# A change to a kernel

A Trainium2 kernel in Tile for eight cores. Each change is traced through the code before it is run; then its result is given, and at the end why.

## The inputs

From the reference program:

~~~python
kernel_name = 'mk_rec_standalone_d1_rec_r8_d2d4fa'
_drawn_inputs = setup_float32
def setup_float32(seed: int=0):
    np.random.seed(seed)
    _w = jnp.asarray
    def _rec_inputs():
        import jax
        import jax.numpy as jnp
        _rk = jax.random.key(0)
        r_x = -0.000292821 + 1.00034 * jax.random.normal(jax.random.fold_in(_rk, 1), (512, 64, 64), jnp.float32)
        return r_x
    r_x = _rec_inputs()
    def _L0_rec_setup():
        import jax, jax.numpy as jnp
        import numpy as np
        B, F, D = (1024, 64, 64)
        key = jax.random.key(0)
        ks = jax.random.split(key, 7)
        return {'x': jax.random.normal(ks[0], (B, F, D), dtype=jnp.float32), 'W1': jax.random.normal(ks[1], (F, F * F), dtype=jnp.float32) * 0.02, 'b1': jax.random.normal(ks[2], (F,), dtype=jnp.float32) * 0.02, 'W2': jax.random.normal(ks[3], (F, F * F), dtype=jnp.float32) * 0.02, 'b2': jax.random.normal(ks[4], (F,), dtype=jnp.float32) * 0.02, 'Wfc': jax.random.normal(ks[5], (1, 2 * F), dtype=jnp.float32) * 0.02, 'bfc': jax.random.normal(ks[6], (1,), dtype=jnp.float32) * 0.02}
    _L0_rec_all = _L0_rec_setup()
    _L0_rec_in = {k: v for k, v in _L0_rec_all.items() if k in ('W1', 'b1', 'W2', 'b2', 'Wfc', 'bfc')}
    del _L0_rec_all
    return {'r_x': r_x, 'L0_rec_W1': _L0_rec_in['W1'], 'L0_rec_b1': _L0_rec_in['b1'], 'L0_rec_W2': _L0_rec_in['W2'], 'L0_rec_b2': _L0_rec_in['b2'], 'L0_rec_Wfc': _L0_rec_in['Wfc'], 'L0_rec_bfc': _L0_rec_in['bfc']}
def setup_float32(seed=0):
    import zlib
    import numpy as np
    out = dict(_drawn_inputs(seed))
    spreads = {}
    factors = {'L0_rec_b2': 4.598}
    for name, (base, spread) in spreads.items():
        noise = np.random.default_rng([zlib.crc32(name.encode()), seed]).standard_normal(out[name].shape)
        drawn = base * np.exp(spread * noise) if base else spread * noise
        out[name] = jnp.asarray(drawn.astype(out[name].dtype))
    for name, factor in factors.items():
        out[name] = (out[name] * factor).astype(out[name].dtype)
    return out
def setup_inputs():
    return {k: jnp.asarray(v).astype(jnp.bfloat16) for k, v in setup_float32(0).items()}
~~~

## The kernel

This version passes the check below.

~~~python
import contextlib
import ml_dtypes
import numpy as np
import concourse.bass as bass
import concourse.tile as tile
from concourse import mybir
BF = mybir.dt.bfloat16
F32 = mybir.dt.float32
AF = mybir.ActivationFunctionType
ALU = mybir.AluOpType
ET = mybir.EngineType
CHUNKS = ([(k // 2, 128 * k, 128) for k in range(4)] + [(k, 256 * k, 256) for k in range(2, 7)]
          + [(7, 1792, 128), (7, 1920, 128)])
NCH = len(CHUNKS)
C4 = 1024
DIRECT0 = 2
POOL_TILES = (2, 2, 2, 2)
BATCH_A = ((0, 1), (2, 3))
BATCH_C = ((1, 2), (3, 0))
BATCH_D = ((0, 2), (1, 3))
def input_shard_spec():
    return {"r_x": (("core_a", "core_b", "hbm"), None, None)}
def off_rows(c, cp, a2):
    return [(16 * c + 8 * a2 + r, 16 * cp + q) for q in range(16) for r in range(8)]
def within_rows(grp, part):
    o = 32 * grp
    if part == 0:
        return [(o + 16 * c + u, o + 16 * c + 8 + v) for c in range(2) for u in range(8) for v in range(8)]
    rows = [(o + 16 * c + 8 * h + u, o + 16 * c + 8 * h + 4 + v)
            for h in range(2) for c in range(2) for u in range(4) for v in range(4)]
    rows += [(o + 16 * c + 4 * m + u, o + 16 * c + 4 * m + 2 + v)
             for u in range(2) for c in range(2) for m in range(4) for v in range(2)]
    rows += [(o + 2 * m, o + 2 * m + 1) for m in range(16)]
    return rows + [None] * 16
def tiles():
    ts = [off_rows(*BATCH_A[g], a2) for g in range(2) for a2 in range(2)]
    ts += [within_rows(g, p) for g in range(2) for p in range(2)]
    ts += [off_rows(*BATCH_C[g], a2) for g in range(2) for a2 in range(2)]
    ts += [off_rows(*BATCH_D[g], a2) for g in range(2) for a2 in range(2)]
    return ts
def constants():
    ts = tiles()
    sel4 = np.zeros((4, 32, 4, 128), np.float32)
    sel2 = np.zeros((2, 64, 8, 128), np.float32)
    selt = np.zeros((128, 16, 64), np.float32)
    for t, rows in enumerate(ts):
        for m, pr in enumerate(rows):
            for i in pr or ():
                selt[m, t, i] = -1.0
                if t >= 8:
                    sel2[:, i, t - 8, m] = 1.0
                else:
                    grp, kind = (t // 2) % 2, 2 * (t // 4) + t % 2
                    sel4[grp::2, i - 32 * grp, kind, m] = 1.0
    bf = ml_dtypes.bfloat16
    ident = np.concatenate([np.eye(64), np.eye(64)], 0)
    return (sel4.reshape(128, 4, 128).astype(bf), sel2.reshape(128, 8, 128).astype(bf),
            selt.astype(bf), ident.astype(bf))
def kernel(tc, ins, outs):
    nc = tc.nc
    x, W1, b1, W2, b2, Wfc, bfc = (ins[k] for k in (
        "r_x", "L0_rec_W1", "L0_rec_b1", "L0_rec_W2", "L0_rec_b2", "L0_rec_Wfc", "L0_rec_bfc"))
    out = outs[0]
    sel4_d, sel2_d, selt_d, id_d = (
        nc.inline_tensor(v, name=n) for v, n in zip(constants(), ("sel4_c", "sel2_c", "selt_c", "id_c")))
    with contextlib.ExitStack() as es:
        cp = es.enter_context(tc.sbuf_pool(name="const", bufs=1))
        xp = es.enter_context(tc.sbuf_pool(name="xp", bufs=4))
        hp = es.enter_context(tc.sbuf_pool(name="hp", bufs=3))
        zp = es.enter_context(tc.sbuf_pool(name="zp", bufs=4))
        zsp = es.enter_context(tc.sbuf_pool(name="zsp", bufs=8))
        dp = es.enter_context(tc.tile_pool(name="dp", bufs=1, space=bass.MemoryType.DRAM))
        accp = es.enter_context(tc.psum_pool(name="accp", bufs=1))
        sqp = es.enter_context(tc.psum_pool(name="sqp", bufs=3))
        es.enter_context(tc.manual_schedule(engines={ET.PE, ET.Activation, ET.DVE, ET.Pool, ET.SP}))
        xs = cp.tile([128, 2048], BF, name="xs")
        xs2 = cp.tile([128, 2048 - C4], BF, name="xs2")
        xh = cp.tile([128, 2, 2, 2048], BF, name="xh")
        sel4 = cp.tile([128, 4, 128], BF, name="sel4")
        sel2 = cp.tile([128, 8, 128], BF, name="sel2")
        selt = cp.tile([128, 16, 64], BF, name="selt")
        ident = cp.tile([128, 64], BF, name="ident")
        wn = cp.tile([128, 4096], BF, name="wn")
        wp1 = cp.tile([64, 16, 128], BF, name="wp1")
        wdg = cp.tile([64, 64], BF, name="wdg")
        wp2 = cp.tile([128, 4096], BF, name="wp2")
        w1t = cp.tile([128, 16, 64], BF, name="w1t")
        w1d = cp.tile([128, 4, 64], BF, name="w1d")
        w2t = cp.tile([128, 32, 64], BF, name="w2t")
        wsq = cp.tile([128, 2, 2, 64], BF, name="wsq")
        bias = cp.tile([128, 2], BF, name="bias")
        wf = cp.tile([64, 1], BF, name="wf")
        wf2 = cp.tile([128, 1], BF, name="wf2")
        wfp = cp.tile([64, 15], BF, name="wfp")
        wfp2 = cp.tile([128, 2, 15], BF, name="wfp2")
        bfct = cp.tile([8, 1], BF, name="bfct")
        y = cp.tile([8, 8], F32, name="y")
        mine = cp.tile([8, 8], BF, name="mine")
        every = cp.tile([8, 8, 8], BF, name="every")
        h1 = [cp.tile([64, 2 * n], BF, name=f"h1_{k}") for k, (_, _, n) in enumerate(CHUNKS)]
        h2 = [cp.tile([128, n], BF, name=f"h2_{k}") for k, (_, _, n) in enumerate(CHUNKS)]
        scr = [dp.tile([8, 8, 2, n], BF, name=f"scr{k}") for k, (_, _, n) in enumerate(CHUNKS)]
        xv = x[:, :, :].rearrange("(g b) i d -> g i b d", g=2)
        def load_xs(eng, c0, n):
            for g in range(2):
                eng.dma_start(xs[64 * g:64 * g + 64, c0:c0 + n].rearrange("i (b d) -> i b d", d=64),
                              xv[g, :, c0 // 64:(c0 + n) // 64, :])
        def store_scr(k):
            _, c0, n = CHUNKS[k]
            for g in range(2):
                nc.sync.dma_start(scr[k][:, :, g, :].rearrange("r a n -> a r n"), xs[64 * g:64 * g + 64, c0:c0 + n])
        X = [None] * NCH
        H = [None] * NCH
        def load_x(k):
            n = CHUNKS[k][2]
            X[k] = xp.tile([128, 8, 2 * n], BF, name="X")
            src = scr[k][:, :, :, :].rearrange("r a g n -> r (a g n)").unsqueeze(0).to_broadcast([16, 8, 16 * n])
            nc.sync.dma_start(X[k][:].rearrange("p a n -> p (a n)"), src)
        def load_xh(c0, c1, eng=nc.sync):
            n = c1 - c0
            for b in range(2):
                for g in range(2):
                    p0 = 64 * g + 16 * (b + 2)
                    eng.dma_start(xh[:, b, g, c0:c0 + n], xs[p0:p0 + 16, c0:c0 + n].unsqueeze(1).to_broadcast([16, 8, n]))
        def twice(ap):
            return ap.unsqueeze(0).to_broadcast([2] + list(ap.shape))
        def load_xs2(c0, n):
            for g in range(2):
                for d, s, m in ((0, 16, 48), (48, 0, 16)):
                    nc.sync.dma_start(xs2[64 * g + d:64 * g + d + m, c0:c0 + n],
                                      xs[64 * g + s:64 * g + s + m, C4 + c0:C4 + c0 + n])
        nc.sync.dma_start(wn[0:64, :], W1[:, :])
        load_xs(nc.sync, 0, 256)
        nc.sync.dma_start(wn[64:128, :], W2[:, :])
        load_xs(nc.sync, 256, 256)
        for k in range(2):
            store_scr(k)
        load_x(0)
        for k in range(2, 4):
            store_scr(k)
        nc.gpsimd.dma_start(sel4[:], sel4_d[:, :, :])
        nc.gpsimd.dma_start(ident[:], id_d[:, :])
        nc.gpsimd.dma_start(sel2[:], sel2_d[:, :, :])
        nc.gpsimd.dma_start(selt[:], selt_d[:, :, :])
        nc.gpsimd.dma_start(bias[:, 0:1], twice(b1[:].unsqueeze(1)))
        nc.vector.memset(wp1[:, 4:8, :], 0.0)
        nc.vector.memset(wsq[:], 0.0)
        nc.vector.memset(wfp[:], 0.0)
        nc.vector.memset(wfp2[:], 0.0)
        def flat(base, dims):
            ap = wn[0:64, 0:1]
            return bass.AP(tensor=ap.tensor, offset=ap.offset + base, ap=[list(ap.ap[0])] + [[s, n] for s, n in dims])
        def padd(eng, t, lo, i0, j0, di, dj, shape):
            n = int(np.prod(shape))
            o_ = wp1[:, t:, :].rearrange("o t m -> o (t m)")[:, lo:lo + n]
            nm = "abc"[:len(shape)]
            o_ = o_.rearrange(f"o ({' '.join(nm)}) -> o {' '.join(nm)}", **dict(zip(nm, shape)))
            d1 = [(64 * i + j, s) for i, j, s in zip(di, dj, shape)]
            d2 = [(64 * j + i, s) for i, j, s in zip(di, dj, shape)]
            eng.tensor_tensor(o_, flat(64 * i0 + j0, d1), flat(64 * j0 + i0, d2), op=ALU.add)
        def sym_off(eng, t0, pairs):
            for n_, (c, cp_) in enumerate(pairs):
                padd(eng, t0 + 2 * n_, 0, 16 * c, 16 * cp_, (8, 0, 1), (0, 1, 0), (2, 16, 8))
        def sym_within(eng, g):
            o = 32 * g
            padd(eng, 4 + 2 * g, 0, o, o + 8, (16, 1, 0), (16, 0, 1), (2, 8, 8))
            for h in range(2):
                padd(eng, 5 + 2 * g, 32 * h, o + 8 * h, o + 8 * h + 4, (16, 1, 0), (16, 0, 1), (2, 4, 4))
            for u in range(2):
                padd(eng, 5 + 2 * g, 64 + 16 * u, o + u, o + 2, (16, 4, 0), (16, 4, 1), (2, 4, 2))
            padd(eng, 5 + 2 * g, 96, o, o + 1, (2,), (2,), (16,))
        W1P = []
        def prep_w1(half):
            if not half:
                W1P.append(accp.tile([128, 16, 64], BF, name="acc2"))
            ps = W1P[0]
            for t in range(8 * half, 8 * half + 8):
                nc.tensor.transpose(ps[:, t, :], wp1[:, t, :], ident[0:64, :])
            nc.vector.tensor_scalar(w1t[:, 8 * half:8 * half + 8, :], ps[:, 8 * half:8 * half + 8, :], 0.5, None, op0=ALU.mult)
        def prep_wsq():
            ps = accp.tile([128, 512], F32, name="acc2")
            cps = [[ps[64 * g:64 * g + 64, 64 * v:64 * v + 64] for g in range(2)] for v in range(2)]
            for g in range(2):
                nc.tensor.matmul(cps[1][g], lhsT=wdg[:], rhs=ident[0:64, :], start=True, stop=False)
            for t in range(16):
                for g in range(2):
                    nc.tensor.matmul(cps[1][g], lhsT=selt[:, t, :], rhs=w1t[:, t, :], start=False, stop=(t == 15))
            for t in range(12, 16):
                for g in range(2):
                    nc.tensor.matmul(cps[0][g], lhsT=selt[:, t, :], rhs=w1t[:, t, :], start=(t == 12), stop=(t == 15))
            for g in range(2):
                nc.vector.tensor_copy(wsq[64 * g:64 * g + 64, 1, g, :], cps[1][g])
            return cps
        def prep_wsq0(cps):
            for g in range(2):
                nc.vector.tensor_tensor(wsq[64 * g:64 * g + 64, 0, g, :], wsq[64 * g:64 * g + 64, 1, g, :], cps[0][g],
                                        op=ALU.subtract)
            nc.vector.tensor_scalar(w1d[:], w1t[:, 12:16, :], 2.0, None, op0=ALU.mult)
        def prep_w2_perm(eng, b):
            v2 = wn[64:128, :].rearrange("o (a r b q) -> o a b q r", r=8, a=8, q=16, b=4)
            eng.tensor_copy(
                wp2[64:128, 1024 * b:1024 * b + 1024].rearrange("o (a q r) -> o a q r", a=8, q=16), v2[:, :, b])
        def prep_w2_t(half):
            ps = accp.tile([128, 16, 64], BF, name="acc2")
            for n_ in range(16):
                tt = 16 * half + n_
                nc.tensor.transpose(ps[:, n_, :], wp2[64:128, tt * 128:(tt + 1) * 128], ident[64:128, :])
            nc.vector.tensor_copy(w2t[:, 16 * half:16 * half + 16, :], ps[:])
        acc1 = [None] * NCH
        acc2 = [None] * NCH
        PS, ZS, XQ, ZD, Z = {}, {}, {}, {}, {}
        def adds(k, bt):
            _, c0, n = CHUNKS[k]
            PS[k, bt] = [sqp.tile([128, 2, 512], F32, name="sq") for _ in range(2)]
            for t2 in range(2):
                if bt < 2 or (bt == 2 and c0 >= C4):
                    src = xs[:, c0:c0 + n] if bt < 2 else xs2[:, c0 - C4:c0 - C4 + n]
                    for g in range(2):
                        for grp in range(2):
                            p0 = 64 * g + 32 * grp
                            nc.tensor.matmul(PS[k, bt][g][:, grp, t2 * n:(t2 + 1) * n],
                                             lhsT=sel4[p0:p0 + 32, 2 * (bt % 2) + t2, :], rhs=src[p0:p0 + 32, :],
                                             start=True, stop=True, tile_position=(p0, 0))
                else:
                    for grp in range(2):
                        for g in range(2):
                            nc.tensor.matmul(PS[k, bt][g][:, grp, t2 * n:(t2 + 1) * n],
                                             lhsT=sel2[64 * g:64 * g + 64, 4 * (bt - 2) + 2 * grp + t2, :],
                                             rhs=xs[64 * g:64 * g + 64, c0:c0 + n], start=True, stop=True)
        def squares(k, bt):
            n = CHUNKS[k][2]
            ZS[k, bt] = [zsp.tile([128, 2, 2 * n], BF, name="zs") for _ in range(2)]
            for g in range(2):
                nc.scalar.activation(ZS[k, bt][g][:], PS[k, bt][g][:, :, 0:2 * n], AF.Square)
        def contr1(k, bt):
            n = CHUNKS[k][2]
            if bt == 0:
                acc1[k] = accp.tile([128, 512], F32, name="acc1")
            for grp in range(2):
                for t2 in range(2):
                    for g in range(2):
                        nc.tensor.matmul(acc1[k][64 * g:64 * g + 64, 0:n], lhsT=w1t[:, 4 * bt + 2 * grp + t2, :],
                                         rhs=ZS[k, bt][g][:, grp, t2 * n:(t2 + 1) * n],
                                         start=(bt == 0 and grp == 0 and t2 == 0),
                                         stop=(bt == 3 and grp == 1 and t2 == 1))
        def xsquare(k):
            _, c0, n = CHUNKS[k]
            XQ[k] = zsp.tile([128, n], BF, name="xq", bufs=3)
            nc.vector.tensor_tensor(XQ[k][:], xs[:, c0:c0 + n], xs[:, c0:c0 + n], op=ALU.mult)
        def contr_sq(k):
            n = CHUNKS[k][2]
            v = 0 if k >= DIRECT0 else 1
            for g in range(2):
                nc.tensor.matmul(acc1[k][64 * g:64 * g + 64, 0:n], lhsT=wsq[:, v, g, :], rhs=XQ[k][:],
                                 start=False, stop=False)
        def direct(k):
            _, c0, n = CHUNKS[k]
            ZD[k] = zsp.tile([128, 4, 2, n], BF, name="zdir", bufs=2)
            for grp, (c, cp_) in enumerate(BATCH_D):
                nc.vector.tensor_tensor(
                    ZD[k][:, 2 * grp:2 * grp + 2], X[k][:, 2 * c:2 * c + 2].rearrange("p a (g n) -> p a g n", g=2),
                    xh[:, cp_ - 2, :, c0:c0 + n].unsqueeze(1).to_broadcast([128, 2, 2, n]), op=ALU.mult)
        def contr_dir(k):
            n = CHUNKS[k][2]
            for t in range(4):
                for g in range(2):
                    nc.tensor.matmul(acc1[k][64 * g:64 * g + 64, 0:n], lhsT=w1d[:, t, :], rhs=ZD[k][:, t, g, :],
                                     start=False, stop=(t == 3))
        def evac(l, k):
            n = CHUNKS[k][2]
            if l == 0:
                for g in range(2):
                    nc.scalar.activation(h1[k][:, g * n:(g + 1) * n], acc1[k][64 * g:64 * g + 64, 0:n], AF.Relu,
                                         bias=bias[64 * g:64 * g + 64, 0:1])
            else:
                nc.scalar.activation(h2[k][:], acc2[k][:, 0:n], AF.Relu, bias=bias[:, 1:2])
        def load_h(k):
            n = CHUNKS[k][2]
            H[k] = hp.tile([128, 4, 2 * n], BF, name="H")
            for b in range(4):
                nc.sync.dma_start(H[k][:, b, :], h1[k][16 * b:16 * b + 16, :].unsqueeze(1).to_broadcast([16, 8, 2 * n]))
        def products(k, b):
            n = CHUNKS[k][2]
            npl = POOL_TILES[b]
            nd = 8 - npl
            zd = zp.tile([128, 8, 2 * n], BF, name="zd")
            zg = zp.tile([128, 2, 2 * n], BF, name="zg")
            Z[k, b] = (zd, zg)
            h = H[k][:, b, :].unsqueeze(1)
            nc.gpsimd.tensor_tensor(zg[:, 0:npl], X[k][:, nd:8], h.to_broadcast([128, npl, 2 * n]), op=ALU.mult)
            nc.vector.tensor_tensor(zd[:, 0:nd], X[k][:, 0:nd], h.to_broadcast([128, nd, 2 * n]), op=ALU.mult)
        def contr2(k, b):
            n = CHUNKS[k][2]
            nd = 8 - POOL_TILES[b]
            if b == 0:
                acc2[k] = accp.tile([128, 512], F32, name="acc2")
            for a in range(8):
                z = Z[k, b][0][:, a] if a < nd else Z[k, b][1][:, a - nd]
                for g in range(2):
                    nc.tensor.matmul(acc2[k][64 * g:64 * g + 64, 0:n], lhsT=w2t[:, b * 8 + a, :],
                                     rhs=z[:, g * n:(g + 1) * n], start=(b == 0 and a == 0), stop=(b == 3 and a == 7))
        def finish1(k):
            evac(0, k)
            load_h(k)
            if k == 0:
                load_x(1)
            if k + 2 < NCH:
                load_x(k + 2)
            if k == 1:
                load_xs(nc.sync, 512, 512)
            if k == 2:
                load_xs(nc.sync, 1024, 1024)
            if 1 <= k and k + 3 < NCH:
                store_scr(k + 3)
            if k == 3:
                load_xs2(0, 1024)
            if k in (2, 4, 6):
                load_xh(256 * k, 256 * k + 512)
        def l1_item(k, s):
            if s < 3 or k < DIRECT0:
                adds(k, s)
                squares(k, s)
                if s == 0:
                    xsquare(k)
            else:
                direct(k)
        def l1_contr(k, s):
            if s < 3 or k < DIRECT0:
                if s == 3:
                    contr_sq(k)
                contr1(k, s)
            else:
                contr_sq(k)
                contr_dir(k)
            if s == 3:
                finish1(k)
        POOLED = {}
        def pool_rows(l, k, first=False, last=False):
            if first:
                POOLED[0] = sqp.tile([128, 2, 512], F32, name="sq")
            row, c0, n = CHUNKS[k]
            o = POOLED[0][0:8, 0, :].rearrange("p (g n) -> p g n", g=2)[:, :, c0 % 256:c0 % 256 + n]
            if l == 0:
                nc.tensor.matmul(o, lhsT=wfp[:, 7 - row:15 - row], rhs=h1[k][:].rearrange("p (g n) -> p g n", g=2),
                                 start=first, stop=last)
            else:
                for g in range(2):
                    nc.tensor.matmul(o[:, g, :], lhsT=wfp2[:, g, 7 - row:15 - row], rhs=h2[k][:],
                                     start=first, stop=last and g == 1)
        sym_off(nc.vector, 0, BATCH_A)
        sym_within(nc.gpsimd, 0)
        sym_within(nc.vector, 1)
        sym_off(nc.gpsimd, 14, BATCH_D[1:])
        sym_off(nc.vector, 8, BATCH_C)
        sym_off(nc.vector, 12, BATCH_D[:1])
        nc.vector.tensor_copy(wdg[:], flat(0, [(65, 64)]))
        for b in (0, 2):
            prep_w2_perm(nc.gpsimd, b)
        load_xh(256, 512, nc.gpsimd)
        l1_item(0, 0)
        l1_item(0, 1)
        prep_w1(0)
        l1_item(0, 2)
        prep_w1(1)
        l1_item(0, 3)
        l1_contr(0, 0)
        l1_contr(0, 1)
        cps = prep_wsq()
        l1_item(1, 0)
        l1_contr(0, 2)
        l1_contr(0, 3)
        for b in (1, 3):
            prep_w2_perm(nc.vector, b)
        prep_wsq0(cps)
        l1_item(1, 1)
        l1_contr(1, 0)
        prep_w2_t(0)
        l1_item(1, 2)
        l1_contr(1, 1)
        prep_w2_t(1)
        l1_item(1, 3)
        l1_contr(1, 2)
        prev1, prev2 = (1, 3), None
        for k in range(NCH):
            for b in range(4):
                if k + 2 < NCH:
                    l1_item(k + 2, b)
                if prev1:
                    l1_contr(*prev1)
                prev1 = (k + 2, b) if k + 2 < NCH else None
                products(k, b)
                if k == 0 and b == 1:
                    nc.sync.dma_start(bias[:, 1:2], twice(b2[:].unsqueeze(1)))
                    nc.sync.dma_start(wf2[:], twice(Wfc[0, 64:128].unsqueeze(1)))
                    nc.sync.dma_start(wf[:], Wfc[0, 0:64].unsqueeze(1))
                    nc.sync.dma_start(bfct[:], bfc[:].unsqueeze(0).to_broadcast([8, 1]))
                if k == 1 and b == 3:
                    nc.vector.tensor_copy(wfp[:, 7:8], wf[:])
                    for g in range(2):
                        nc.vector.tensor_copy(wfp2[64 * g:64 * g + 64, g, 7:8], wf2[64 * g:64 * g + 64, :])
                if prev2:
                    contr2(*prev2)
                    if prev2[1] == 3:
                        evac(1, prev2[0])
                if k == NCH - 2:
                    for n_ in range(3 * b, min(3 * b + 3, NCH)):
                        pool_rows(0, (n_ + 4) % NCH, first=(n_ == 0))
                if k == NCH - 1:
                    for n_ in range(3 * b, min(3 * b + 3, NCH - 2)):
                        pool_rows(1, n_)
                    if b == 2:
                        pool_rows(1, NCH - 2)
                prev2 = (k, b)
        contr2(*prev2)
        evac(1, prev2[0])
        pool_rows(1, NCH - 1, last=True)
        pl = POOLED[0]
        nc.vector.tensor_reduce(y[:], pl[0:8, 0, :].rearrange("p (b d) -> p b d", d=64), axis=mybir.AxisListType.X, op=ALU.add)
        nc.vector.tensor_scalar(mine[:], y[:], bfct[:], None, op0=ALU.add)
        with tc.collective(replica_groups=[list(range(8))], shared_outs=[every[:]], sems=1) as cc:
            (recv,) = cc.sems
            cc.remote_dma_broadcast_einops(every[:], mine[:], remote_sem=recv, repeat="R p f -> S p R f")
            cc.wait_inc(recv, 16, acquire=[every[:]])
        nc.sync.dma_start(out[:, 0].rearrange("(rg k b) -> k rg b", k=8, b=4), every[:].rearrange("k r (g b) -> k (r g) b", g=2))
~~~

## The check

Each version is built for the chip and then run in the instruction-level simulator with its race detector on. The run must end, and the outputs must be finite and agree with the reference within bounds. A version can fail by a data race, a semaphore race, a deadlock, NaN or inf, wrong values, a read of memory that it has not written, or a refusal by the build. The simulator fills memory that was never written with NaN and refuses most reads of bytes that still belong to an earlier tile. Tile gives a tile its slot at its first write; tiles of one tag take their slots in the order in which the code first writes them, while other ready work may be reordered; a deadlock over slots is found when the kernel is built.

## Change 1, to the kernel above

~~~diff
--- before.py
+++ after.py
@@ -13,7 +13,7 @@
           + [(7, 1792, 128), (7, 1920, 128)])
 NCH = len(CHUNKS)
 C4 = 1024
-DIRECT0 = 2
+DIRECT0 = 3
 POOL_TILES = (2, 2, 2, 2)
 BATCH_A = ((0, 1), (2, 3))
 BATCH_C = ((1, 2), (3, 0))
@@ -89,8 +89,7 @@
         w2t = cp.tile([128, 32, 64], BF, name="w2t")
         wsq = cp.tile([128, 2, 2, 64], BF, name="wsq")
         bias = cp.tile([128, 2], BF, name="bias")
-        wf = cp.tile([64, 1], BF, name="wf")
-        wf2 = cp.tile([128, 1], BF, name="wf2")
+        wf = cp.tile([128, 1], BF, name="wf")
         wfp = cp.tile([64, 15], BF, name="wfp")
         wfp2 = cp.tile([128, 2, 15], BF, name="wfp2")
         bfct = cp.tile([8, 1], BF, name="bfct")
@@ -133,11 +132,13 @@
         load_xs(nc.sync, 0, 256)
         nc.sync.dma_start(wn[64:128, :], W2[:, :])
         load_xs(nc.sync, 256, 256)
-        for k in range(2):
-            store_scr(k)
+        store_scr(0)
+        store_scr(1)
+        load_xs(nc.sync, 512, 512)
+        load_xs(nc.sync, 1024, 1024)
+        store_scr(2)
         load_x(0)
-        for k in range(2, 4):
-            store_scr(k)
+        store_scr(3)
         nc.gpsimd.dma_start(sel4[:], sel4_d[:, :, :])
         nc.gpsimd.dma_start(ident[:], id_d[:, :])
         nc.gpsimd.dma_start(sel2[:], sel2_d[:, :, :])
@@ -185,11 +186,11 @@
             for t in range(16):
                 for g in range(2):
                     nc.tensor.matmul(cps[1][g], lhsT=selt[:, t, :], rhs=w1t[:, t, :], start=False, stop=(t == 15))
+            for g in range(2):
+                nc.vector.tensor_copy(wsq[64 * g:64 * g + 64, 1, g, :], cps[1][g])
             for t in range(12, 16):
                 for g in range(2):
                     nc.tensor.matmul(cps[0][g], lhsT=selt[:, t, :], rhs=w1t[:, t, :], start=(t == 12), stop=(t == 15))
-            for g in range(2):
-                nc.vector.tensor_copy(wsq[64 * g:64 * g + 64, 1, g, :], cps[1][g])
             return cps
         def prep_wsq0(cps):
             for g in range(2):
@@ -241,8 +242,7 @@
                     for g in range(2):
                         nc.tensor.matmul(acc1[k][64 * g:64 * g + 64, 0:n], lhsT=w1t[:, 4 * bt + 2 * grp + t2, :],
                                          rhs=ZS[k, bt][g][:, grp, t2 * n:(t2 + 1) * n],
-                                         start=(bt == 0 and grp == 0 and t2 == 0),
-                                         stop=(bt == 3 and grp == 1 and t2 == 1))
+                                         start=(bt == 0 and grp == 0 and t2 == 0), stop=False)
         def xsquare(k):
             _, c0, n = CHUNKS[k]
             XQ[k] = zsp.tile([128, n], BF, name="xq", bufs=3)
@@ -252,7 +252,7 @@
             v = 0 if k >= DIRECT0 else 1
             for g in range(2):
                 nc.tensor.matmul(acc1[k][64 * g:64 * g + 64, 0:n], lhsT=wsq[:, v, g, :], rhs=XQ[k][:],
-                                 start=False, stop=False)
+                                 start=False, stop=True)
         def direct(k):
             _, c0, n = CHUNKS[k]
             ZD[k] = zsp.tile([128, 4, 2, n], BF, name="zdir", bufs=2)
@@ -265,7 +265,7 @@
             for t in range(4):
                 for g in range(2):
                     nc.tensor.matmul(acc1[k][64 * g:64 * g + 64, 0:n], lhsT=w1d[:, t, :], rhs=ZD[k][:, t, g, :],
-                                     start=False, stop=(t == 3))
+                                     start=False, stop=False)
         def evac(l, k):
             n = CHUNKS[k][2]
             if l == 0:
@@ -302,14 +302,8 @@
         def finish1(k):
             evac(0, k)
             load_h(k)
-            if k == 0:
-                load_x(1)
-            if k + 2 < NCH:
-                load_x(k + 2)
-            if k == 1:
-                load_xs(nc.sync, 512, 512)
-            if k == 2:
-                load_xs(nc.sync, 1024, 1024)
+            for j in ((1,), (2,), (3, 4), (5,))[k] if k < 4 else range(k + 2, min(k + 3, NCH)):
+                load_x(j)
             if 1 <= k and k + 3 < NCH:
                 store_scr(k + 3)
             if k == 3:
@@ -326,13 +320,11 @@
                 direct(k)
         def l1_contr(k, s):
             if s < 3 or k < DIRECT0:
-                if s == 3:
-                    contr_sq(k)
                 contr1(k, s)
             else:
-                contr_sq(k)
                 contr_dir(k)
             if s == 3:
+                contr_sq(k)
                 finish1(k)
         POOLED = {}
         def pool_rows(l, k, first=False, last=False):
@@ -354,30 +346,29 @@
         sym_off(nc.vector, 8, BATCH_C)
         sym_off(nc.vector, 12, BATCH_D[:1])
         nc.vector.tensor_copy(wdg[:], flat(0, [(65, 64)]))
-        for b in (0, 2):
-            prep_w2_perm(nc.gpsimd, b)
-        load_xh(256, 512, nc.gpsimd)
+        prep_w2_perm(nc.gpsimd, 1)
+        nc.gpsimd.dma_start(bias[:, 1:2], twice(b2[:].unsqueeze(1)))
+        load_xh(384, 512, nc.gpsimd)
         l1_item(0, 0)
         l1_item(0, 1)
         prep_w1(0)
+        prep_w1(1)
         l1_item(0, 2)
-        prep_w1(1)
+        l1_contr(0, 0)
         l1_item(0, 3)
-        l1_contr(0, 0)
         l1_contr(0, 1)
-        cps = prep_wsq()
+        for b in (0, 2, 3):
+            prep_w2_perm(nc.vector, b)
+        prep_wsq0(prep_wsq())
         l1_item(1, 0)
         l1_contr(0, 2)
+        prep_w2_t(0)
         l1_contr(0, 3)
-        for b in (1, 3):
-            prep_w2_perm(nc.vector, b)
-        prep_wsq0(cps)
         l1_item(1, 1)
         l1_contr(1, 0)
-        prep_w2_t(0)
+        prep_w2_t(1)
         l1_item(1, 2)
         l1_contr(1, 1)
-        prep_w2_t(1)
         l1_item(1, 3)
         l1_contr(1, 2)
         prev1, prev2 = (1, 3), None
@@ -389,15 +380,13 @@
                     l1_contr(*prev1)
                 prev1 = (k + 2, b) if k + 2 < NCH else None
                 products(k, b)
-                if k == 0 and b == 1:
-                    nc.sync.dma_start(bias[:, 1:2], twice(b2[:].unsqueeze(1)))
-                    nc.sync.dma_start(wf2[:], twice(Wfc[0, 64:128].unsqueeze(1)))
-                    nc.sync.dma_start(wf[:], Wfc[0, 0:64].unsqueeze(1))
+                if k == 3 and b == 2:
+                    nc.sync.dma_start(wf[:], Wfc[0, :].unsqueeze(1))
                     nc.sync.dma_start(bfct[:], bfc[:].unsqueeze(0).to_broadcast([8, 1]))
-                if k == 1 and b == 3:
-                    nc.vector.tensor_copy(wfp[:, 7:8], wf[:])
+                if k == 5 and b == 3:
+                    nc.vector.tensor_copy(wfp[:, 7:8], wf[0:64, :])
                     for g in range(2):
-                        nc.vector.tensor_copy(wfp2[64 * g:64 * g + 64, g, 7:8], wf2[64 * g:64 * g + 64, :])
+                        nc.vector.tensor_copy(wfp2[64 * g:64 * g + 64, g, 7:8], wf[64:128, :])
                 if prev2:
                     contr2(*prev2)
                     if prev2[1] == 3:
~~~

### Trace

1. The diff, in order.
 - `DIRECT0` 2→3: chunk 2 (row 1, c0=256, n=128) moves to the four-adds path.
 - `wf` becomes [128,1]; `wf2` is removed.
 - Start-up SP order: both remaining `load_xs` and `store_scr(2)` come before `load_x(0)`.
 - `prep_wsq`: the copy of `cps[1]` moves ahead of the `cps[0]` matmuls (tag acc2, one bank).
 - `contr1` and `contr_dir` never stop; `contr_sq` stops, and is issued last.
 - `finish1`: new `load_x` schedule (tag X, 4 slots); no `load_xs`.
 - Preparation: `w2` block 1 on Pool, blocks 0, 2, 3 on DVE; `bias[:,1:2]` by a Pool DMA; `load_xh(384, 512)`; new order of items.
 - Classifier weights load at k=3, b=2 and are copied at k=5, b=3.

2. Chunk 2 on the other path. `l1_item(2, 3)` at loop k=0, b=3 now calls `adds(2,3)`. With bt=3 it takes the else branch: `sel2` index 4+2*grp+t2 runs 4..7, matching `BATCH_D` (tiles 12..15, minus 8). It fills columns 0:256 of each half, and `squares` reads `0:2 * n` = 256. Then `contr1(2,3)` uses `w1t` 12..15, and `contr_sq(2)` takes v=1 because 2 < 3. `wsq[:,1]` is the full correction over t=0..15, right for four square batches; v=0 excludes 12..15 and serves k≥3. The arithmetic agrees.

3. Is anything in `xh` left unwritten? The start now fills only 384:512. The first `direct` is k=3, with c0=384, n=128: exactly those columns. k=4 (c0=512) runs at loop 2, b=3; `load_xh(512,1024)` comes from `finish1(2)` at loop 1, b=0. k=6 (1024) runs at loop 4; `finish1(4)` at loop 3 loads 1024:1536. k=8 (1536) runs at loop 6, loaded by `finish1(6)` at loop 5. Columns 256:384 have no reader.

4. Are the `X` loads in time, and do slots cycle into a wait? Trips: start loads X0; `finish1(0)` X1; `finish1(1)` (loop 0, b=0) X2; `finish1(2)` (loop 1, b=0) X3 and X4; `finish1(3)` (loop 2, b=0) X5; then k+2, so `finish1(8)` loads X10 and `finish1(9)` gets `range(11, 11)`, nothing. X4 takes X0's slot, whose last reader is `products(0,3)` in loop 0, already issued. That reader needs H0, loaded earlier on SP, so SP waiting for X4 blocks nothing it depends on. X5 replaces X1 after loop 1; X6 replaces X2 at loop 3. Readers: `products(1)` has X1, `products(2)` has X2, `direct(3)` at loop 1, b=3 has X3, `direct(4)` at loop 2 has X4. No cycle.

5. Is every `scr` stored before its load? 0..3 are stored at the start. `finish1(1)` stores 4, and X4 loads in `finish1(2)`. `finish1(2)` stores 5, and X5 loads in `finish1(3)`. `finish1(7)` stores 10, and X10 loads in `finish1(8)`. `store_scr(4)` reads xs 512:768, now loaded at the start. `load_xs2` at `finish1(3)` reads xs 1024:2048, loaded too. The early `load_xs` writes columns that nothing read before.

6. Accumulation into `acc1`. Start stays on bt=0, grp=0, t2=0 for each g, which cover separate quadrants. `l1_contr` at s=3 runs `contr1` or `contr_dir`, then `contr_sq` with stop, then `finish1`. Every chunk passes through it, so each group closes before `evac(0, k)`. The Trainium skill's PSUM page says that the last flag has no effect and that the first flag clears bits; no new first flag was added. XQ has three slots: XQ3 at loop 1, b=0 reuses XQ0, consumed by `contr_sq(0)` before the loop.

7. `prep_wsq`, the moved copy. DVE reads columns 64:128 of the bank in which PE next writes columns 0:64, same quadrants: could they collide? The copy is recorded before `cps[0]`'s matmuls on the same tile `ps`, and Tile orders two engines in one bank of a tensor. So PE waits for DVE. DVE's earlier work (`w1t`, permutes) depends on no later PE instruction. The t=12 start clears bits of the finished `cps[1]`, not data. `prep_wsq0` then reads `wsq[:,1]` from SBUF and one PSUM operand, `cps[0]`. Closed by the dependency on `ps`.

8. Tag acc2, one slot: W1P (both halves now adjacent), `ps`, two `prep_w2_t` tiles, `acc2[0]` in loop 0, b=1. Each predecessor's last DVE read is recorded before the next first write. `prep_w1(1)` needs wp1 8..15, written by the `sym_off` calls above. `prep_w2_t(0)` needs permute blocks 0 (DVE) and 1 (Pool); half 1 needs 2 and 3 (DVE), all traced earlier. Pool and DVE write disjoint 1024-column blocks of `wp2`, all in SBUF.

9. Tags zs, sq and acc1 in the new prologue. At `l1_item(0,3)` eight zs tiles have been made; `squares(1,0)` reuses those of `contr1(0,0)`, which PE already has ahead of it. sq tiles wait only on ACT squares, whose zs slots are free. `acc1[1]` is first written in `contr1(1,0)`, after `l1_contr(0,3)` evacuated `acc1[0]`. `contr_sq(0)` comes after `prep_wsq`, so `wsq` is full, its off-blocks zeroed by the memset.

10. Classifier weights and bias. `Wfc[0, :].unsqueeze(1)` is [128,1], filling `wf`. `wf[0:64]` goes to `wfp`; `wf[64:128]` to both halves of `wfp2`, the former `wf2` contents. For g=0 the copy reads partitions 64..127 and writes 0..63: one input, per-operand starts in whole quadrants; the Vector engine page of the Trainium skill models input and output quadrants separately, and for such a one-input copy a start quadrant that differs from the last one read or written merely holds the instruction. First use is `pool_rows` at k=9, after k=5. `bias[:,1:2]` is written by Pool's DMA long before `evac(1, 0)`; `bfct` at k=3. No `wf2` remains.

11. The riskiest access is the `cps[1]` copy between two PE groups in one bank, closed by the recorded dependency within `ps`; next is X4 in X0's slot, closed by `products(0,3)` preceding it. No fault stands after the trace, so the forecast is that the check is met.

Verdict before the run: it passes the check (chance of passing: 88 in 100).

### Result

The version passed the check.

## Why change 1 passed

A near version deadlocked:

~~~text
concourse.bass_interp.DeadlockException: Deadlock detected!
Tile acc2_395 (needed by I-396, InstMatmult from kernel.py::208) is waiting for a slot of tag 'acc2' (without tag= or offset=, a tile's tag is its name) of pool 'accp' (bufs=1); all of that tag's slots are held by acc2_326.
If the tiles on a line above must be live at the same time, raise bufs= for their tag or give some of them another tag.
Core 0, ins I-397, InstMatmult from kernel.py::208 deadlocked waiting for instruction I-396, InstMatmult from kernel.py::208 to start in instruction I-397
[cut]
~~~

From that version to this one:

~~~diff
--- before.py
+++ after.py
@@ -360,5 +360,5 @@
         for b in (0, 2, 3):
             prep_w2_perm(nc.vector, b)
-        cps = prep_wsq()
+        prep_wsq0(prep_wsq())
         l1_item(1, 0)
         l1_contr(0, 2)
@@ -366,5 +366,4 @@
         l1_contr(0, 3)
         l1_item(1, 1)
-        prep_wsq0(cps)
         l1_contr(1, 0)
         prep_w2_t(1)
~~~

The tightest place is tag `acc2` of `accp`, which has `bufs=1`. `prep_wsq()` fills such a tile, and `prep_wsq0` makes its last read, of `cps[0]`. This change moves `prep_w2_t(0)` up between `l1_contr(0, 2)` and `l1_contr(0, 3)`. The line that keeps it right is `prep_wsq0(prep_wsq())`: both the copy of `cps[1]` and the subtraction are issued before `prep_w2_t(0)` asks for the slot.

The near version kept `cps = prep_wsq()` and read `cps[0]` only after `l1_item(1, 1)`, later than `prep_w2_t(0)`. There `acc2_395` waits for the slot held by `acc2_326`. Counted from the hunk headers of change 1, line 208 is the transpose in `prep_w2_t`. The numbers 326 to 394 fit the tiles and instructions from the tile of `prep_wsq` through `l1_contr(0, 2)`, so the holder is the `prep_wsq` tile and the waiter is the tile of `prep_w2_t(0)`. DVE's order then closes the cycle: the `tensor_copy` into `w2t` needs the transposes and stands before `prep_wsq0`, the read that would free the slot.

The message gives the one slot and the tile that holds it; the code adds that this tile still has a reader to come. The kernel before the change also read `cps[0]` late, but its `prep_wsq0(cps)` stood before `prep_w2_t(0)`.

On a chip. No chip run of this version is shown, and a pass in the simulator leaves that open.

The trace in hindsight. Step 8 decided it: it lists the tiles of `acc2` in order and finds that each predecessor's last DVE read is recorded before the next first write, which is what the near version broke. Step 11 puts the `cps[1]` copy first instead, yet step 8 had already closed the slot risk. The pass settles, for the simulator, the `X` slot order of step 4, the `xh` columns of step 3 and the bank order of step 7.

To carry over. When a prologue is reordered around a one-slot PSUM tag, check that the last read of each tile of that tag is issued before the next tile's first write, including reads made by a later helper through a returned handle such as `cps`.
